# A change to a kernel

A Trainium2 kernel in Tile. Each change is traced through the code before it is run; then its result is given, and at the end why.

## The inputs

From the reference program:

~~~python
kernel_name = 'mk_cond_seq_d4_seqx_r4_95fc21'
~~~

The reference program's inputs, by name, type and shape:

~~~text
x: float32 [8, 512, 256]
itok_B_34_63: int32 [8]
fside_Bx16xSxS_0: float32 [8, 16, 512, 512]
itok_B_0_15: int32 [8]
condB_theta: float32 [8]
condB_phi: float32 [8]
mask_Bx1xSxS_bk0: bool [8, 1, 512, 512]
L0_cond_W_ada: float32 [256, 512]
L0_cond_b_ada: float32 [512]
L0_cond_Wq: float32 [256, 256]
L0_cond_bq: float32 [256]
L0_cond_Wk: float32 [256, 256]
L0_cond_bk: float32 [256]
L0_cond_Wv: float32 [256, 256]
L0_cond_bv: float32 [256]
L0_cond_Wo: float32 [256, 256]
L0_cond_bo: float32 [256]
L0_cond_W1: float32 [256, 1024]
L0_cond_b1: float32 [1024]
L0_cond_W2: float32 [1024, 256]
L0_cond_b2: float32 [256]
L0_cond_g2: float32 [256]
L0_cond_beta2: float32 [256]
L1_cond_down_W: float32 [64, 256]
L1_cond_down_b: float32 [64]
L1_cond_up_W: float32 [256, 64]
L1_cond_up_b: float32 [256]
L1_cond_expert_W: float32 [16, 64, 64]
L1_cond_expert_b: float32 [16, 64]
L1_cond_domain_emb: float32 [16, 64]
L1_cond_ln_gamma: float32 [256]
L1_cond_ln_beta: float32 [256]
L3_cond_down_W: float32 [64, 256]
L3_cond_down_b: float32 [64]
L3_cond_up_W: float32 [256, 64]
L3_cond_up_b: float32 [256]
L3_cond_expert_W: float32 [16, 64, 64]
L3_cond_expert_b: float32 [16, 64]
L3_cond_domain_emb: float32 [16, 64]
L3_cond_ln_gamma: float32 [256]
L3_cond_ln_beta: float32 [256]
~~~

## The kernel

This version passes the check below.

~~~python
from contextlib import ExitStack
import numpy as np
import concourse.bass as bass
import concourse.tile as tile
from concourse import mybir
from concourse.masks import make_identity
from concourse._compat import with_exitstack
F32 = mybir.dt.float32
BF16 = mybir.dt.bfloat16
I32 = mybir.dt.int32
U32 = mybir.dt.uint32
AF = mybir.ActivationFunctionType
ALU = mybir.AluOpType
AX = mybir.AxisListType
P = 128
B, S, D, H, HD, FF = 8, 512, 256, 16, 16, 1024
NT = S // P
NC = D // P
NG = H // 4
NF = FF // P
A, E = 64, 16
A1 = A + 1
AW = A + 2
EPS = 1e-5
MASKED = -1e30
ROUND = 12582912.0
TWO_PI_HI = 6.28125
TWO_PI_LO = 0.0019353071795864769
PI_IN = 3.1415925
C_BQ, C_BK, C_B1, C_G2, C_BETA2, C_DB, C_FREQ, N_COLS = 0, 4, 8, 16, 18, 20, 22, 23
R_ADA, R_BV, R_BO, R_B2, R_UPB, R_GAM, R_BET, N_ROWS = 0, 2, 3, 4, 5, 7, 9, 11
@with_exitstack
def conditioned_sequence_kernel(
    ctx: ExitStack,
    tc: tile.TileContext,
    x: bass.AP,
    bias: bass.AP,
    mask: bass.AP,
    steps: bass.AP,
    domain: bass.AP,
    angles: bass.AP,
    cols_in: bass.AP,
    rows_in: bass.AP,
    w_ada: bass.AP,
    w_q: bass.AP,
    w_k: bass.AP,
    w_v: bass.AP,
    w_o: bass.AP,
    w_1: bass.AP,
    w_2: bass.AP,
    down_w: bass.AP,
    up_w: bass.AP,
    experts: bass.AP,
    out: bass.AP,
):
    nc = tc.nc
    PSUM = bass.MemoryType.PSUM
    const = ctx.enter_context(tc.tile_pool(name="const", bufs=1))
    seq = ctx.enter_context(tc.tile_pool(name="seq", bufs=2))
    att = ctx.enter_context(tc.tile_pool(name="att", bufs=2))
    small = ctx.enter_context(tc.tile_pool(name="small", bufs=4))
    ps_sc = ctx.enter_context(tc.tile_pool(name="ps_sc", bufs=4, space=PSUM))
    ps_pt = ctx.enter_context(tc.tile_pool(name="ps_pt", bufs=2, space=PSUM))
    ps_bg = ctx.enter_context(tc.tile_pool(name="ps_bg", bufs=2, space=PSUM))
    ctx.enter_context(tc.manual_schedule(engines={mybir.EngineType.PE}))
    def load_x(b):
        res = seq.tile([P, NT, D], F32, tag="res", name=f"res_{b}", bufs=3)
        nc.sync.dma_start(res, x[b].rearrange("(t p) d -> p t d", p=P))
        return res
    def load_mask(b):
        m8 = seq.tile([P, NT, S], mybir.dt.uint8, tag="m8", name=f"m8_{b}", bufs=1)
        nc.sync.dma_start(m8, mask[b].rearrange("(t p) k -> p t k", p=P))
        return m8
    def load_bias(u):
        b, g, qt = u
        t = att.tile([P, 4, S], F32, tag="bias", name=f"bias_{b}_{g}_{qt}", bufs=2)
        nc.sync.dma_start(
            t,
            bias[b, 4 * g : 4 * g + 4, qt * P : (qt + 1) * P, :].rearrange("h p k -> p h k"),
        )
        return t
    cols = const.tile([P, N_COLS], F32, tag="cols", name="cols")
    nc.sync.dma_start(cols, cols_in)
    steps_i = const.tile([P, B], I32, tag="steps_i", name="steps_i")
    nc.sync.dma_start(steps_i, steps.partition_broadcast(P))
    ang = const.tile([P, 3 * B], F32, tag="ang", name="ang")
    nc.sync.dma_start(ang[:, B:], angles.partition_broadcast(P))
    dom_i = const.tile([A, B], I32, tag="dom_i", name="dom_i")
    nc.sync.dma_start(dom_i, domain.partition_broadcast(A))
    res_first = load_x(0)
    first = att.tile([P, 3, NC, 2 * D], F32, tag="pT", name="first_weights")
    nc.scalar.dma_start(first[:, 0], w_ada.rearrange("(c p) n -> p c n", p=P))
    nc.scalar.dma_start(first[:, 1], w_q.rearrange("(c p) n -> p c n", p=P))
    nc.scalar.dma_start(first[:, 2], w_k.rearrange("(c p) n -> p c n", p=P))
    b_ada = const.tile([B, 2, D], F32, tag="b_ada", name="b_ada")
    nc.sync.dma_start(
        b_ada.rearrange("p r d -> p (r d)"), rows_in[: 2 * D].partition_broadcast(B)
    )
    bqk2 = const.tile([P, 8], F32, tag="bqk2", name="bqk2")
    nc.gpsimd.memset(bqk2, 0.0)
    for j in range(4):
        nc.sync.dma_start(bqk2[32 * j + HD : 32 * j + 32, :], cols_in[32 * j : 32 * j + HD, 0:8])
    rows3 = const.tile([P, 3, D], F32, tag="rows3", name="rows3")
    nc.sync.dma_start(
        rows3.rearrange("p r d -> p (r d)"),
        rows_in[R_BV * D : (R_B2 + 1) * D].partition_broadcast(P),
    )
    wv = const.tile([P, NC, D], F32, tag="wv", name="wv")
    nc.scalar.dma_start(wv, w_v.rearrange("(c p) n -> p c n", p=P))
    m8_first = load_mask(0)
    wo = const.tile([P, NC, D], F32, tag="wo", name="wo")
    wo_rows = w_o.rearrange("(c m e) n -> m e c n", c=NC, e=32)
    for m in range(8):
        nc.scalar.dma_start(wo[HD * m : HD * (m + 1)], wo_rows[m, :HD])
    w1 = const.tile([P, NC, FF], F32, tag="w1", name="w1")
    nc.scalar.dma_start(w1, w_1.rearrange("(c p) n -> p c n", p=P))
    w2 = const.tile([P, NF, D], F32, tag="w2", name="w2")
    nc.scalar.dma_start(w2, w_2.rearrange("(c p) n -> p c n", p=P))
    rows4 = const.tile([P, 4, D], F32, tag="rows4", name="rows4")
    nc.scalar.dma_start(
        rows4.rearrange("p r d -> p (r d)"),
        rows_in[R_GAM * D : (R_BET + 2) * D].partition_broadcast(P),
    )
    wd = const.tile([P, 2, NC, A], F32, tag="wd", name="wd")
    nc.scalar.dma_start(wd, down_w.rearrange("l (c p) a -> p l c a", p=P))
    wu = const.tile([A1, 2, D], F32, tag="wu", name="wu")
    nc.scalar.dma_start(wu[:A], up_w.rearrange("l a d -> a l d"))
    nc.scalar.dma_start(
        wu[A:A1].rearrange("p l d -> p (l d)"), rows_in[None, R_UPB * D : (R_UPB + 2) * D]
    )
    ident = const.tile([P, P], F32, tag="ident", name="ident")
    make_identity(nc, ident)
    ident16 = const.tile([P, P], BF16, tag="ident16", name="ident16")
    nc.vector.tensor_copy(ident16, ident)
    neg_half = const.tile([P, NT], F32, tag="neg_half", name="neg_half")
    nc.gpsimd.memset(neg_half, -0.5)
    halves = const.tile([P, 2], F32, tag="halves", name="halves")
    id4 = ident.rearrange("p (j u d) -> p u j d", u=2, d=HD)
    for u in range(2):
        nc.vector.tensor_reduce(halves[:, u : u + 1], id4[:, u], AX.XY, ALU.add)
    nc.vector.tensor_scalar(halves, halves, 1.0 / float(np.sqrt(HD)), None, ALU.mult)
    bk = const.tile([P, NC], F32, tag="bk", name="bk")
    nc.vector.tensor_tensor(
        bk,
        cols[:, C_BK : C_BK + NG].rearrange("p (c u) -> p c u", u=2)[:, :, 0],
        bqk2[:, 4:8].rearrange("p (c u) -> p c u", u=2)[:, :, 1],
        ALU.add,
    )
    wq = const.tile([P, NC, NC, P], F32, tag="wq", name="wq")
    wk = const.tile([P, NC, NC, P], F32, tag="wk", name="wk")
    for n, w in ((1, wq), (2, wk)):
        for k in range(NC):
            for c in range(NC):
                src = first[:, n, k, c * 2 * P : (c + 1) * 2 * P]
                src = src.rearrange("p (u j e) -> p u j e", u=2, e=32)[:, :, :, :HD]
                dst = w[:, k, c, :].rearrange("p (j u d) -> p u j d", u=2, d=HD)
                nc.gpsimd.tensor_copy(dst, src)
    v_pads = []
    for i in range(2):
        v_pad = const.tile([P, NT, H, 32], F32, tag=f"v_pad{i}", name=f"v_pad{i}")
        nc.gpsimd.memset(v_pad, 0.0)
        nc.gpsimd.memset(v_pad[:, :, :, HD : HD + 1], 1.0)
        v_pads.append(v_pad)
    hids = []
    for l in range(2):
        hid = const.tile([A1, S], F32, tag=f"hid{l}", name=f"hid{l}")
        nc.gpsimd.memset(hid[A:A1, :], 1.0)
        hids.append(hid)
    BV, BO, B2 = 0, 1, 2
    def row_nt(t, r):
        return t[:, r : r + 1, :].to_broadcast([P, NT, D])
    nc.vector.tensor_scalar(b_ada[:, 0, :], b_ada[:, 0, :], 1.0, None, ALU.add)
    b1s = const.tile([P, NF], F32, tag="b1s", name="b1s")
    nc.vector.tensor_scalar(b1s, cols[:, C_B1 : C_B1 + NF], 0.851, None, ALU.mult)
    stepf = small.tile([P, B], F32, tag="stepf", name="stepf", bufs=1)
    nc.vector.tensor_copy(stepf, steps_i)
    nc.vector.tensor_scalar(
        ang[:, :B], stepf, 40.0, cols[:, C_FREQ : C_FREQ + 1], ALU.mult, ALU.mult
    )
    turns = small.tile([P, 3 * B], F32, tag="turns", name="turns", bufs=1)
    nc.vector.tensor_scalar(turns, ang, float(1.0 / (2.0 * np.pi)), None, ALU.mult)
    nc.vector.tensor_scalar(turns, turns, ROUND, ROUND, ALU.add, ALU.subtract)
    red = small.tile([P, 3 * B], F32, tag="red", name="red", bufs=1)
    nc.vector.scalar_tensor_tensor(red, turns, -TWO_PI_HI, ang, ALU.mult, ALU.add)
    nc.vector.scalar_tensor_tensor(red, turns, -TWO_PI_LO, red, ALU.mult, ALU.add)
    nc.vector.tensor_scalar(red, red, PI_IN, -PI_IN, ALU.min, ALU.max)
    sn = const.tile([P, 3 * B], F32, tag="sn", name="sn")
    nc.scalar.activation(sn, red, AF.Sin)
    cs = const.tile([P, 3 * B], F32, tag="cs", name="cs")
    nc.scalar.activation(cs, red, AF.Sin, scale=0.5)
    nc.vector.tensor_tensor(cs, cs, cs, ALU.mult)
    nc.vector.tensor_scalar(cs, cs, -2.0, 1.0, ALU.mult, ALU.add)
    emb = const.tile([P, NC, B], F32, tag="emb", name="emb")
    for c, t in enumerate((sn, cs)):
        sg = small.tile([P, B], F32, tag="sg", name=f"sg_{c}", bufs=2)
        nc.scalar.activation(sg, t[:, :B], AF.Sigmoid)
        nc.vector.tensor_tensor(emb[:, c, :], sg, t[:, :B], ALU.mult)
    ps = ps_bg.tile([B, 2 * D], F32, tag="bg", name="p_ada")
    for c in range(NC):
        nc.tensor.matmul(
            ps, emb[:, c, :], first[:, 0, c, :], start=(c == 0), stop=(c == NC - 1)
        )
    ada = const.tile([B, 2 * D], F32, tag="ada", name="ada")
    nc.vector.tensor_tensor(ada, ps, b_ada.rearrange("p r d -> p (r d)"), ALU.add)
    ada_rows = tc.dram_tile([B, 2 * D], F32, name="ada_rows")
    nc.sync.dma_start(ada_rows, ada)
    rc = const.tile([P, B, 4], F32, tag="rc", name="rc")
    rs = const.tile([P, B, 4], F32, tag="rs", name="rs")
    for j in range(2):
        a = slice((j + 1) * B, (j + 2) * B)
        for i in range(2):
            nc.vector.tensor_copy(rc[:, :, 2 * j + i], cs[:, a])
        nc.vector.tensor_copy(rs[:, :, 2 * j], sn[:, a])
        nc.vector.tensor_scalar(rs[:, :, 2 * j + 1], sn[:, a], -1.0, None, ALU.mult)
    def layernorm(dst, src, name):
        st = small.tile([P, NT, 6], F32, tag="st", name=f"st_{name}", bufs=2)
        mv = small.tile([P, NT, 2], F32, tag="mv", name=f"mv_{name}", bufs=2)
        for t in range(NT):
            nc.vector.bn_stats(st[:, t, :], src[:, t, :])
            nc.vector.bn_aggr(mv[:, t, :], st[:, t, :])
        rstd = small.tile([P, NT], F32, tag="rstd", name=f"rstd_{name}", bufs=2)
        nc.gpsimd.tensor_scalar(rstd, mv[:, :, 1], EPS, 1.0, ALU.add, ALU.mult)
        nc.gpsimd.tensor_tensor(rstd, rstd, neg_half, ALU.pow)
        for t in range(NT):
            nc.vector.tensor_scalar(
                dst[:, t, :], src[:, t, :], mv[:, t, 0:1], rstd[:, t : t + 1],
                ALU.subtract, ALU.mult,
            )
    def transposed(dst, src, name, scale=None, shift=None):
        for c in range(NC):
            ps = ps_bg.tile([P, S], F32, tag="bg", name=f"pT_{name}_{c}")
            for t in range(NT):
                nc.tensor.transpose(
                    ps[:, t * P : (t + 1) * P], src[:, t, c * P : (c + 1) * P], ident
                )
            if scale is None:
                nc.scalar.copy(dst[:, c, :], ps)
            else:
                nc.vector.tensor_scalar(
                    dst[:, c, :], ps, cols[:, scale + c : scale + c + 1],
                    cols[:, shift + c : shift + c + 1], ALU.mult, ALU.add,
                )
            yield 0.44, (1 if c == NC - 1 else 0)
    def new_xT(name):
        return seq.tile([P, NC, S], F32, tag="xT", name=f"xT_{name}", bufs=2)
    def token_matmuls(name, pairs, width, done):
        for t2 in range(NT // 2):
            ps = ps_bg.tile([P, 2, width], F32, tag="bg", name=f"p_{name}_{t2}")
            cost = 0.0
            for i in range(2):
                terms = pairs(2 * t2 + i)
                for n, (lhsT, rhs) in enumerate(terms):
                    nc.tensor.matmul(
                        ps[:, i, :], lhsT, rhs, start=(n == 0), stop=(n == len(terms) - 1)
                    )
                    cost += 0.43
            done(slice(2 * t2, 2 * t2 + 2), ps)
            yield cost, 0
    state = {}
    def prepare(b, res=None, m8=None):
        res = load_x(b) if res is None else res
        m8 = load_mask(b) if m8 is None else m8
        mod = seq.tile([P, 2, D], F32, tag="mod", name=f"mod_{b}", bufs=1)
        nc.sync.dma_start(
            mod.rearrange("p r d -> p (r d)"), ada_rows[b].partition_broadcast(P)
        )
        neg = seq.tile([P, NT, S], BF16, tag="neg", name=f"neg_{b}")
        nc.vector.tensor_scalar(neg, m8, MASKED, None, ALU.mult)
        yield 0.0, 1
        layernorm(res, res, f"in_{b}")
        yield 0.0, 1
        nc.gpsimd.tensor_tensor(
            res, res, mod[:, 0:1, :].to_broadcast([P, NT, D]), ALU.mult
        )
        nc.gpsimd.tensor_tensor(res, res, mod[:, 1:2, :].to_broadcast([P, NT, D]), ALU.add)
        yield 0.0, 6
        xT = new_xT(f"in_{b}")
        yield from transposed(xT, res, f"in_{b}")
        nc.gpsimd.tensor_tensor(res, res, row_nt(rows3, BO), ALU.add)
        qz = seq.tile([P, 2, NC, S], F32, tag="qz", name=f"qz_{b}")
        kT = seq.tile([P, NC, S], F32, tag="kT", name=f"kT_{b}")
        for c in range(NC):
            ps = ps_bg.tile([P, S], F32, tag="bg", name=f"p_q_{b}_{c}")
            for k in range(NC):
                nc.tensor.matmul(
                    ps, wq[:, k, c, :], xT[:, k, :], start=(k == 0), stop=(k == NC - 1)
                )
            for u in range(2):
                bcol = cols[:, C_BQ + 2 * c : C_BQ + 2 * c + 1] if u == 0 else (
                    bqk2[:, 2 * c + 1 : 2 * c + 2]
                )
                nc.vector.tensor_scalar(
                    qz[:, u, c, :], ps, bcol, halves[:, u : u + 1], ALU.add, ALU.mult
                )
            yield 1.72, 0
            ps = ps_bg.tile([P, S], F32, tag="bg", name=f"p_k_{b}_{c}")
            for k in range(NC):
                nc.tensor.matmul(
                    ps, wk[:, k, c, :], xT[:, k, :], start=(k == 0), stop=(k == NC - 1)
                )
            nc.scalar.activation(kT[:, c, :], ps, AF.Identity, bias=bk[:, c : c + 1])
            yield 1.72, 0
        v_pad = v_pads[b % 2]
        bv = rows3[:, BV, :].rearrange("p (h d) -> p h d", h=H)
        def add_bv(ts, ps):
            for i in range(2):
                nc.vector.tensor_tensor(
                    v_pad[:, ts.start + i, :, :HD],
                    ps[:, i, :].rearrange("p (h d) -> p h d", h=H), bv, ALU.add,
                )
        yield from token_matmuls(
            f"v_{b}",
            lambda t: [(xT[:, c, t * P : (t + 1) * P], wv[:, c, :]) for c in range(NC)],
            D, add_bv,
        )
        state[b] = (res, neg, qz, kT, v_pad)
    def scores(u, bias_t):
        b, g, qt = u
        c, par = divmod(g, 2)
        _, neg, qz, kT, _ = state[b]
        n = f"{b}_{g}_{qt}"
        qs = slice(qt * P, (qt + 1) * P)
        tiles = []
        for j in range(4):
            sc = ps_sc.tile([P, S], F32, tag="sc", name=f"sc_{n}_{j}")
            nc.tensor.matmul(sc, ident16, neg[:, qt, :], start=True, stop=False)
            tiles.append(sc)
        for j in range(4):
            strip = slice(32 * j, 32 * j + 32)
            nc.tensor.matmul(
                tiles[j], qz[strip, par, c, qs], kT[strip, c, :], start=False, stop=True
            )
        low = small.tile([P, 4], F32, tag="low", name=f"low_{n}")
        dif = []
        for j in range(4):
            d = att.tile([P, S], F32, tag="dif", name=f"dif_{n}_{j}", bufs=8)
            nc.vector.tensor_tensor_reduce(
                d, tiles[j], bias_t[:, j, :], -1.0, 3.0e38, ALU.add, ALU.min, low[:, j : j + 1]
            )
            nc.gpsimd.tensor_scalar(d, d, -1.0, low[:, j : j + 1], ALU.mult, ALU.add)
            dif.append(d)
        return dif
    def turned(u, dif, pT, heads):
        b, g, qt = u
        qs = slice((qt % 2) * P, (qt % 2 + 1) * P)
        for j in heads:
            ps = ps_pt.tile([P, NT, P], F32, tag="pt", name=f"pt_{b}_{g}_{qt}_{j}")
            for kc in range(NT):
                nc.tensor.transpose(ps[:, kc, :], dif[j][:, kc * P : (kc + 1) * P], ident)
            nc.scalar.activation(pT[:, :, j, qs], ps, AF.Exp)
    def values(u, pT):
        b, g, qt = u
        half = qt // 2
        v_pad = state[b][4]
        n = f"{b}_{g}_{half}"
        if g == 0 and half == 0:
            live[b] = seq.tile([P, NT, H, HD], F32, tag="ctx", name=f"ctx_{b}", bufs=1)
        pv = ps_bg.tile([P, 2 * P], F32, tag="bg", name=f"pv_{n}")
        for kc in range(NT):
            for j in range(4):
                nc.tensor.matmul(
                    pv[32 * j : 32 * j + 32, :], v_pad[:, kc, 4 * g + j, :], pT[:, kc, j, :],
                    start=(kc == 0), stop=(kc == NT - 1),
                )
        sb = small.tile([P, 2 * P], F32, tag="pvs", name=f"pvs_{n}", bufs=2)
        nc.scalar.copy(sb, pv)
        return sb
    def normalised(u, sb):
        b, g, qt = u
        half = qt // 2
        n = f"{b}_{g}_{half}"
        ps = ps_bg.tile([P, 2, 4, 32], F32, tag="bg", name=f"pc_{n}")
        for i in range(2):
            nc.tensor.transpose(
                ps[:, i].rearrange("p j e -> p (j e)"), sb[:, i * P : (i + 1) * P], ident
            )
        inv = small.tile([P, 2, 4], F32, tag="inv", name=f"inv_{n}", bufs=2)
        nc.vector.reciprocal(inv, ps[:, :, :, HD])
        nc.vector.tensor_tensor(
            live[b][:, 2 * half : 2 * half + 2, 4 * g : 4 * g + 4, :], ps[:, :, :, :HD],
            inv.unsqueeze(3).to_broadcast([P, 2, 4, HD]), ALU.mult,
        )
    live = {}
    def project(b, res):
        c_rows = live.pop(b).rearrange("p t h d -> p t (h d)")
        cT = new_xT(f"ctx_{b}")
        yield from transposed(cT, c_rows, f"ctx_{b}")
        def add(ts, ps):
            nc.vector.tensor_tensor(res[:, ts, :], ps, res[:, ts, :], ALU.add)
        yield from token_matmuls(
            f"o_{b}",
            lambda t: [(cT[:, c, t * P : (t + 1) * P], wo[:, c, :]) for c in range(NC)],
            D, add,
        )
    def feed_forward(b, res):
        hat = seq.tile([P, NT, D], F32, tag="tmp", name=f"hat_{b}", bufs=1)
        layernorm(hat, res, f"ff_{b}")
        nc.gpsimd.tensor_tensor(res, res, row_nt(rows3, B2), ALU.add)
        yield 0.0, 4
        hT = new_xT(f"ff_{b}")
        yield from transposed(hT, hat, f"ff_{b}", C_G2, C_BETA2)
        for half in range(2):
            hs = slice(half * 2 * P, (half + 1) * 2 * P)
            gT = seq.tile([P, NF, 2 * P], F32, tag="gT", name=f"gT_{b}_{half}", bufs=1)
            for f2 in range(NF // 2):
                ps = ps_bg.tile([P, 2, 2 * P], F32, tag="bg", name=f"p_h_{b}_{half}_{f2}")
                sg = seq.tile([P, 2, 2 * P], F32, tag="sig", name=f"sig_{b}_{half}_{f2}", bufs=1)
                for i in range(2):
                    f = 2 * f2 + i
                    for c in range(NC):
                        nc.tensor.matmul(
                            ps[:, i, :], w1[:, c, f * P : (f + 1) * P], hT[:, c, hs],
                            start=(c == 0), stop=(c == NC - 1),
                        )
                for i in range(2):
                    f = 2 * f2 + i
                    nc.scalar.activation(
                        sg[:, i, :], ps[:, i, :], AF.Tanh, bias=b1s[:, f : f + 1], scale=0.851
                    )
                nc.gpsimd.tensor_scalar(sg, sg, 0.5, 0.5, ALU.mult, ALU.add)
                for i in range(2):
                    f = 2 * f2 + i
                    nc.vector.scalar_tensor_tensor(
                        gT[:, f, :], ps[:, i, :], cols[:, C_B1 + f : C_B1 + f + 1], sg[:, i, :],
                        ALU.add, ALU.mult,
                    )
                yield 1.72, 0
            yield 0.0, 1
            ps = ps_bg.tile([P, 2, D], F32, tag="bg", name=f"p_f_{b}_{half}")
            for i in range(2):
                for f in range(NF):
                    nc.tensor.matmul(
                        ps[:, i, :], gT[:, f, i * P : (i + 1) * P], w2[:, f, :],
                        start=(f == 0), stop=(f == NF - 1),
                    )
                    if f % 4 == 3:
                        yield 1.72, 0
            ts = slice(2 * half, 2 * half + 2)
            nc.vector.tensor_tensor(res[:, ts, :], ps, res[:, ts, :], ALU.add)
        yield 0.0, 1
    def adapter(b, l, res):
        xT = new_xT(f"ad{l}_{b}")
        yield from transposed(xT, res, f"ad{l}_{b}")
        ps = ps_bg.tile([A1, D], F32, tag="bg", name=f"p_eu{l}_{b}")
        nc.tensor.matmul(ps, ewT[l][:, b, :], wu[:, l, :], start=True, stop=True)
        eu = seq.tile([A1, D], F32, tag="eu", name=f"eu{l}_{b}", bufs=1)
        nc.vector.tensor_copy(eu, ps)
        ps = ps_bg.tile([A, S], F32, tag="bg", name=f"p_d{l}_{b}")
        for c in range(NC):
            nc.tensor.matmul(ps, wd[:, l, c, :], xT[:, c, :], start=(c == 0), stop=(c == NC - 1))
        hid = hids[l]
        nc.scalar.activation(hid[:A, :], ps, AF.Gelu, bias=cols[:A, C_DB + l : C_DB + l + 1])
        yield 2.15, 2
        def add(ts, ps):
            nc.vector.tensor_tensor(res[:, ts, :], ps, res[:, ts, :], ALU.add)
        yield from token_matmuls(
            f"u{l}_{b}", lambda t: [(hid[:, t * P : (t + 1) * P], eu)], D, add
        )
        layernorm(res, res, f"ad{l}_{b}")
        nc.gpsimd.tensor_tensor(res, res, row_nt(rows4, l), ALU.mult)
        nc.gpsimd.tensor_tensor(res, res, row_nt(rows4, 2 + l), ALU.add)
        yield 0.0, 1
    def rotate(b, res):
        tmp = seq.tile([P, NT, D], F32, tag="tmp", name=f"rot_{b}", bufs=1)
        n4 = NT * D // 4
        xv = res.rearrange("p t (g e) -> p (t g) e", e=4)
        tv = tmp.rearrange("p t (g e) -> p (t g) e", e=4)
        xs = res.rearrange("p t (g u v) -> p (t g) u v", u=2, v=2)
        tsw = tmp.rearrange("p t (g u v) -> p (t g) u v", u=2, v=2)
        rs2 = rs[:, b : b + 1, :].rearrange("p o (u v) -> p o u v", v=2)
        for v in range(2):
            nc.gpsimd.tensor_tensor(
                tsw[:, :, :, v], xs[:, :, :, 1 - v],
                rs2[:, :, :, v].to_broadcast([P, n4, 2]), ALU.mult,
            )
        nc.gpsimd.tensor_tensor(xv, xv, rc[:, b : b + 1, :].to_broadcast([P, n4, 4]), ALU.mult)
        nc.gpsimd.tensor_tensor(xv, xv, tv, ALU.add)
        yield 0.0, 10
    def finish(b):
        res = state[b][0]
        yield from project(b, res)
        yield from feed_forward(b, res)
        yield from adapter(b, 0, res)
        yield from rotate(b, res)
        yield from adapter(b, 1, res)
        nc.gpsimd.dma_start(out[b].rearrange("(t p) d -> p t d", p=P), res)
    ewT = []
    def gather_experts():
        domf = small.tile([A, B], F32, tag="domf", name="domf", bufs=1)
        nc.vector.tensor_copy(domf, dom_i)
        clip = small.tile([A, B], F32, tag="clip", name="clip", bufs=1)
        nc.vector.tensor_scalar(clip, domf, 0.0, float(E - 1), ALU.max, ALU.min)
        valid = const.tile([A, B], F32, tag="valid", name="valid")
        nc.vector.tensor_tensor(valid, domf, clip, ALU.is_equal)
        invalid = const.tile([A, B], F32, tag="invalid", name="invalid")
        nc.vector.tensor_scalar(invalid, valid, -1.0, 1.0, ALU.mult, ALU.add)
        part_i = small.tile([A, 1], I32, tag="part_i", name="part_i", bufs=1)
        nc.gpsimd.iota(part_i, pattern=[[0, 1]], base=0, channel_multiplier=1)
        part = small.tile([A, 1], F32, tag="part", name="part", bufs=1)
        nc.vector.tensor_copy(part, part_i)
        offs = const.tile([A, B], U32, tag="offs", name="offs")
        nc.vector.tensor_scalar(offs, clip, float(A), part, ALU.mult, ALU.add)
        for l in range(2):
            raw = seq.tile([A, B, AW], F32, tag="tmp", name=f"ew{l}", bufs=1)
            for b in range(B):
                nc.gpsimd.indirect_dma_start(
                    out=raw[:, b, :],
                    out_offset=None,
                    in_=experts[l],
                    in_offset=bass.IndirectOffsetOnAxis(ap=offs[:, b : b + 1], axis=0),
                )
            w = raw[:, :, :A]
            nc.vector.tensor_tensor(w, w, valid.unsqueeze(2).to_broadcast([A, B, A]), ALU.mult)
            keep = seq.tile([A, B, A], F32, tag="sig", name=f"keep{l}", bufs=1)
            for b in range(B):
                nc.vector.tensor_scalar(
                    keep[:, b, :], ident[:A, :A], invalid[:, b : b + 1], None, ALU.mult
                )
            nc.vector.tensor_tensor(w, w, keep, ALU.add)
            t = const.tile([A1, B, A1], F32, tag=f"ewT{l}", name=f"ewT{l}")
            nc.gpsimd.memset(t[A:A1], 0.0)
            nc.gpsimd.memset(t[A:A1, :, A:A1], 1.0)
            nc.vector.tensor_tensor(raw[:, :, A], raw[:, :, A], valid, ALU.mult)
            nc.vector.tensor_tensor(t[:A, :, A], raw[:, :, A], raw[:, :, A + 1], ALU.add)
            ps = ps_bg.tile([A, B, A], F32, tag="bg", name=f"p_ew{l}")
            for b in range(B):
                nc.tensor.transpose(ps[:, b, :], raw[:, b, :A], ident[:A, :A])
            nc.vector.tensor_copy(t[:A, :, :A], ps)
            ewT.append(t)
            yield 0.9, 6
    class Others:
        def __init__(self, gens, per_slot):
            self.gens = [[g, 0] for g in gens]
            self.per_slot, self.slot, self.due, self.put = per_slot, 0, 0.0, 0.0
        def fill(self):
            self.slot += 1
            self.due += self.per_slot
            while self.put < self.due:
                for entry in self.gens:
                    if entry[1] <= self.slot:
                        break
                else:
                    return
                got = next(entry[0], None)
                if got is None:
                    self.gens.remove(entry)
                else:
                    self.put += got[0]
                    entry[1] = self.slot + got[1]
        def flush(self):
            while self.gens:
                entry = self.gens[0]
                if next(entry[0], None) is None:
                    self.gens.remove(entry)
    for _ in prepare(0, res_first, m8_first):
        pass
    units = [(b, g, qt) for b in range(B) for g in range(NG) for qt in range(NT)]
    per_batch = NG * NT
    other = Others([prepare(1), gather_experts()], 0.9)
    difs, pTs, sums = {}, {}, {}
    for n in range(len(units) + 4):
        u = units[n] if n < len(units) else None
        if u is not None:
            if n and n % per_batch == 0:
                other.flush()
            difs[n] = scores(u, load_bias(u))
        other.fill()
        if 0 <= n - 1 < len(units):
            b, g, qt = units[n - 1]
            if qt % 2 == 0:
                pTs[(b, g, qt // 2)] = att.tile(
                    [P, NT, 4, 2 * P], F32, tag="pT", name=f"pT_{b}_{g}_{qt // 2}"
                )
            pT = pTs[(b, g, qt // 2)]
            turned(units[n - 1], difs[n - 1], pT, (0, 1))
        other.fill()
        if 0 <= n - 1 < len(units):
            turned(units[n - 1], difs.pop(n - 1), pT, (2, 3))
        other.fill()
        m = n - 2
        if 0 <= m < len(units) and units[m][2] % 2 == 1:
            b, g, qt = units[m]
            sums[m] = values(units[m], pTs.pop((b, g, qt // 2)))
        m = n - 3
        if 0 <= m < len(units) and units[m][2] % 2 == 1:
            normalised(units[m], sums.pop(m))
            if (m + 1) % per_batch == 0:
                b = units[m][0]
                other.flush()
                other = Others([finish(b)] + ([prepare(b + 2)] if b + 2 < B else []), 1.05)
        other.fill()
    other.flush()
def _laid_out(i):
    f = np.float32
    asf = {k: np.asarray(v) for k, v in i.items()}
    def heads_padded(w):
        p = np.zeros((w.shape[0], H, 32), f)
        p[:, :, :HD] = w.reshape(w.shape[0], H, HD)
        return p.reshape(w.shape[0], H * 32)
    def as_cols(v):
        return v.reshape(-1, P).T
    def padded(v):
        p = np.zeros((P, 1), f)
        p[: v.shape[0], 0] = v
        return p
    L0 = {k[8:]: v for k, v in asf.items() if k.startswith("L0_cond_")}
    Ls = [
        {k[8:]: v for k, v in asf.items() if k.startswith(f"L{n}_cond_")} for n in (1, 3)
    ]
    half = D // 2
    freqs = np.exp(np.arange(half, dtype=f) * f(-np.log(10000.0) / (half - 1))).astype(f)
    cols = np.concatenate(
        [
            as_cols(heads_padded(L0["bq"][None])[0]),
            as_cols(heads_padded(L0["bk"][None])[0]),
            as_cols(L0["b1"]),
            as_cols(L0["g2"]),
            as_cols(L0["beta2"]),
            padded(Ls[0]["down_b"]),
            padded(Ls[1]["down_b"]),
            freqs[:, None],
        ],
        axis=1,
    )
    rows = np.concatenate(
        [L0["b_ada"], L0["bv"], L0["bo"], L0["b2"]]
        + [L[k] for k in ("up_b", "ln_gamma", "ln_beta") for L in Ls]
    )
    experts = []
    for L in Ls:
        t = np.concatenate(
            [
                L["expert_W"].transpose(0, 2, 1),
                L["expert_b"][:, :, None],
                L["domain_emb"][:, :, None],
            ],
            axis=2,
        )
        experts.append(t.reshape(E * A, AW))
    return {
        "x": asf["x"],
        "bias": asf["fside_Bx16xSxS_0"],
        "mask": asf["mask_Bx1xSxS_bk0"].reshape(B, S, S),
        "steps": asf["itok_B_34_63"],
        "domain": asf["itok_B_0_15"],
        "angles": np.concatenate([asf["condB_theta"], asf["condB_phi"]]),
        "cols": cols,
        "rows": rows,
        "w_ada": L0["W_ada"],
        "w_q": heads_padded(L0["Wq"]),
        "w_k": heads_padded(L0["Wk"]),
        "w_v": L0["Wv"],
        "w_o": heads_padded(L0["Wo"].T).T,
        "w_1": L0["W1"],
        "w_2": L0["W2"],
        "down_w": np.stack([L["down_W"].T for L in Ls]),
        "up_w": np.stack([L["up_W"].T for L in Ls]),
        "experts0": experts[0],
        "experts1": experts[1],
    }
def kernel(**inputs):
    import concourse.bacc as bacc
    from concourse.bass_utils import run_bass_kernel_spmd
    nc = bacc.Bacc("TRN2", target_bir_lowering=False, num_devices=1)
    arrays, args = {}, {}
    for name, a in _laid_out(inputs).items():
        a = np.ascontiguousarray(a)
        arrays[f"in_{name}"] = a
        args[name] = nc.dram_tensor(
            f"in_{name}", a.shape, mybir.dt.from_np(a.dtype), kind="ExternalInput"
        ).ap()
    out = nc.dram_tensor("out", (B, S, D), F32, kind="ExternalOutput").ap()
    experts = [args.pop("experts0"), args.pop("experts1")]
    with tile.TileContext(nc) as tc:
        conditioned_sequence_kernel(tc, *args.values(), experts, out)
    r = run_bass_kernel_spmd(nc, [arrays], core_ids=[0])
    return r.results[0]["out"]
~~~

## The check

Each version is built for the chip and then run in the instruction-level simulator with its race detector on. The run must end, and the outputs must be finite and agree with the reference within bounds. A version can fail by a data race, a semaphore race, a deadlock, NaN or inf, wrong values, a read of memory that it has not written, or a refusal by the build. The simulator fills memory that was never written with NaN and refuses most reads of bytes that still belong to an earlier tile. Tile gives a tile its slot at its first write; tiles of one tag take their slots in the order in which the code first writes them, while other ready work may be reordered; a deadlock over slots is found when the kernel is built.

## Change 1, to the kernel above

~~~diff
--- before.py
+++ after.py
@@ -18,6 +18,7 @@
 NC = D // P
 NG = H // 4
 NF = FF // P
+NK = S // 32
 A, E = 64, 16
 A1 = A + 1
 AW = A + 2
@@ -60,8 +61,7 @@
     att = ctx.enter_context(tc.tile_pool(name="att", bufs=2))
     small = ctx.enter_context(tc.tile_pool(name="small", bufs=4))
     ps_sc = ctx.enter_context(tc.tile_pool(name="ps_sc", bufs=4, space=PSUM))
-    ps_pt = ctx.enter_context(tc.tile_pool(name="ps_pt", bufs=2, space=PSUM))
-    ps_bg = ctx.enter_context(tc.tile_pool(name="ps_bg", bufs=2, space=PSUM))
+    ps_bg = ctx.enter_context(tc.tile_pool(name="ps_bg", bufs=4, space=PSUM))
     ctx.enter_context(tc.manual_schedule(engines={mybir.EngineType.PE}))
     def load_x(b):
         res = seq.tile([P, NT, D], F32, tag="res", name=f"res_{b}", bufs=3)
@@ -88,11 +88,11 @@
     dom_i = const.tile([A, B], I32, tag="dom_i", name="dom_i")
     nc.sync.dma_start(dom_i, domain.partition_broadcast(A))
     res_first = load_x(0)
-    first = att.tile([P, 3, NC, 2 * D], F32, tag="pT", name="first_weights")
+    first = att.tile([P, 3, NC, 2 * D], F32, tag="pT", name="first_weights", bufs=3)
     nc.scalar.dma_start(first[:, 0], w_ada.rearrange("(c p) n -> p c n", p=P))
     nc.scalar.dma_start(first[:, 1], w_q.rearrange("(c p) n -> p c n", p=P))
     nc.scalar.dma_start(first[:, 2], w_k.rearrange("(c p) n -> p c n", p=P))
-    b_ada = const.tile([B, 2, D], F32, tag="b_ada", name="b_ada")
+    b_ada = seq.tile([B, 2, D], F32, tag="sig", name="b_ada", bufs=1)
     nc.sync.dma_start(
         b_ada.rearrange("p r d -> p (r d)"), rows_in[: 2 * D].partition_broadcast(B)
     )
@@ -155,17 +155,19 @@
                 src = src.rearrange("p (u j e) -> p u j e", u=2, e=32)[:, :, :, :HD]
                 dst = w[:, k, c, :].rearrange("p (j u d) -> p u j d", u=2, d=HD)
                 nc.gpsimd.tensor_copy(dst, src)
-    v_pads = []
+    v_reps = []
     for i in range(2):
-        v_pad = const.tile([P, NT, H, 32], F32, tag=f"v_pad{i}", name=f"v_pad{i}")
-        nc.gpsimd.memset(v_pad, 0.0)
-        nc.gpsimd.memset(v_pad[:, :, :, HD : HD + 1], 1.0)
-        v_pads.append(v_pad)
-    hids = []
-    for l in range(2):
-        hid = const.tile([A1, S], F32, tag=f"hid{l}", name=f"hid{l}")
-        nc.gpsimd.memset(hid[A:A1, :], 1.0)
-        hids.append(hid)
+        v_rep = const.tile([P, NK, HD + 1, 4], F32, tag=f"v_rep{i}", name=f"v_rep{i}")
+        nc.gpsimd.memset(v_rep[:, :, HD, :], 1.0)
+        v_reps.append(v_rep)
+    hid = const.tile([A1, S], F32, tag="hid", name="hid")
+    nc.gpsimd.memset(hid[A:A1, :], 1.0)
+    bqh = const.tile([P, 2, NC], F32, tag="bqh", name="bqh")
+    for u, src in enumerate((cols[:, C_BQ : C_BQ + NG], bqk2[:, :4])):
+        nc.vector.tensor_scalar(
+            bqh[:, u], src.rearrange("p (c u) -> p c u", u=2)[:, :, u], halves[:, u : u + 1],
+            None, ALU.mult,
+        )
     BV, BO, B2 = 0, 1, 2
     def row_nt(t, r):
         return t[:, r : r + 1, :].to_broadcast([P, NT, D])
@@ -200,7 +202,7 @@
         nc.tensor.matmul(
             ps, emb[:, c, :], first[:, 0, c, :], start=(c == 0), stop=(c == NC - 1)
         )
-    ada = const.tile([B, 2 * D], F32, tag="ada", name="ada")
+    ada = seq.tile([B, 2 * D], F32, tag="vc", name="ada", bufs=1)
     nc.vector.tensor_tensor(ada, ps, b_ada.rearrange("p r d -> p (r d)"), ALU.add)
     ada_rows = tc.dram_tile([B, 2 * D], F32, name="ada_rows")
     nc.sync.dma_start(ada_rows, ada)
@@ -222,7 +224,7 @@
         nc.gpsimd.tensor_scalar(rstd, mv[:, :, 1], EPS, 1.0, ALU.add, ALU.mult)
         nc.gpsimd.tensor_tensor(rstd, rstd, neg_half, ALU.pow)
         for t in range(NT):
-            nc.vector.tensor_scalar(
+            nc.gpsimd.tensor_scalar(
                 dst[:, t, :], src[:, t, :], mv[:, t, 0:1], rstd[:, t : t + 1],
                 ALU.subtract, ALU.mult,
             )
@@ -236,9 +238,9 @@
             if scale is None:
                 nc.scalar.copy(dst[:, c, :], ps)
             else:
-                nc.vector.tensor_scalar(
-                    dst[:, c, :], ps, cols[:, scale + c : scale + c + 1],
-                    cols[:, shift + c : shift + c + 1], ALU.mult, ALU.add,
+                nc.scalar.activation(
+                    dst[:, c, :], ps, AF.Identity, bias=cols[:, shift + c : shift + c + 1],
+                    scale=cols[:, scale + c : scale + c + 1],
                 )
             yield 0.44, (1 if c == NC - 1 else 0)
     def new_xT(name):
@@ -256,7 +258,11 @@
                     cost += 0.43
             done(slice(2 * t2, 2 * t2 + 2), ps)
             yield cost, 0
-    state = {}
+    state, masks, negs = {}, {}, {}
+    def negative(b, qt):
+        t = seq.tile([P, S], BF16, tag=f"neg{qt}", name=f"neg_{b}_{qt}", bufs=1)
+        nc.gpsimd.tensor_scalar(t, masks[b][:, qt, :], MASKED, None, ALU.mult)
+        negs[(b, qt)] = t
     def prepare(b, res=None, m8=None):
         res = load_x(b) if res is None else res
         m8 = load_mask(b) if m8 is None else m8
@@ -264,8 +270,7 @@
         nc.sync.dma_start(
             mod.rearrange("p r d -> p (r d)"), ada_rows[b].partition_broadcast(P)
         )
-        neg = seq.tile([P, NT, S], BF16, tag="neg", name=f"neg_{b}")
-        nc.vector.tensor_scalar(neg, m8, MASKED, None, ALU.mult)
+        masks[b] = m8
         yield 0.0, 1
         layernorm(res, res, f"in_{b}")
         yield 0.0, 1
@@ -286,11 +291,9 @@
                     ps, wq[:, k, c, :], xT[:, k, :], start=(k == 0), stop=(k == NC - 1)
                 )
             for u in range(2):
-                bcol = cols[:, C_BQ + 2 * c : C_BQ + 2 * c + 1] if u == 0 else (
-                    bqk2[:, 2 * c + 1 : 2 * c + 2]
-                )
-                nc.vector.tensor_scalar(
-                    qz[:, u, c, :], ps, bcol, halves[:, u : u + 1], ALU.add, ALU.mult
+                nc.scalar.activation(
+                    qz[:, u, c, :], ps, AF.Identity, bias=bqh[:, u, c : c + 1],
+                    scale=halves[:, u : u + 1],
                 )
             yield 1.72, 0
             ps = ps_bg.tile([P, S], F32, tag="bg", name=f"p_k_{b}_{c}")
@@ -300,30 +303,44 @@
                 )
             nc.scalar.activation(kT[:, c, :], ps, AF.Identity, bias=bk[:, c : c + 1])
             yield 1.72, 0
-        v_pad = v_pads[b % 2]
-        bv = rows3[:, BV, :].rearrange("p (h d) -> p h d", h=H)
+        bv = rows3[:, BV, :].rearrange("p (g j d) -> p g d j", g=NG, j=4)
+        v_rows = tc.dram_tile([S, D], F32, name=f"v_rows_{b}")
         def add_bv(ts, ps):
+            vc = seq.tile([P, 2, NG, HD, 4], F32, tag="vc", name=f"vc_{b}_{ts.start}", bufs=1)
             for i in range(2):
                 nc.vector.tensor_tensor(
-                    v_pad[:, ts.start + i, :, :HD],
-                    ps[:, i, :].rearrange("p (h d) -> p h d", h=H), bv, ALU.add,
+                    vc[:, i], ps[:, i, :].rearrange("p (g j d) -> p g d j", g=NG, j=4), bv,
+                    ALU.add,
                 )
+            nc.sync.dma_start(
+                v_rows.rearrange("(t p) f -> p t f", p=P)[:, ts, :],
+                vc.rearrange("p t g d j -> p t (g d j)"),
+            )
         yield from token_matmuls(
             f"v_{b}",
             lambda t: [(xT[:, c, t * P : (t + 1) * P], wv[:, c, :]) for c in range(NC)],
             D, add_bv,
         )
-        state[b] = (res, neg, qz, kT, v_pad)
+        state[b] = (res, v_rows, qz, kT)
+    def load_values(b, g):
+        v_rep = v_reps[(b * NG + g) % 2]
+        src = state[b][1].rearrange("(m k) (g f) -> k m g f", k=32, g=NG)
+        for a in range(4):
+            nc.sync.dma_start(
+                v_rep[32 * a : 32 * a + 32, :, :HD, :].rearrange("p m d j -> p m (d j)"),
+                src[:, :, g, :],
+            )
+        return v_rep
     def scores(u, bias_t):
         b, g, qt = u
         c, par = divmod(g, 2)
-        _, neg, qz, kT, _ = state[b]
+        _, _, qz, kT = state[b]
         n = f"{b}_{g}_{qt}"
         qs = slice(qt * P, (qt + 1) * P)
         tiles = []
         for j in range(4):
             sc = ps_sc.tile([P, S], F32, tag="sc", name=f"sc_{n}_{j}")
-            nc.tensor.matmul(sc, ident16, neg[:, qt, :], start=True, stop=False)
+            nc.tensor.matmul(sc, ident16, negs[(b, qt)], start=True, stop=False)
             tiles.append(sc)
         for j in range(4):
             strip = slice(32 * j, 32 * j + 32)
@@ -331,54 +348,55 @@
                 tiles[j], qz[strip, par, c, qs], kT[strip, c, :], start=False, stop=True
             )
         low = small.tile([P, 4], F32, tag="low", name=f"low_{n}")
-        dif = []
+        d = att.tile([P, 4, S], F32, tag="dif", name=f"dif_{n}")
         for j in range(4):
-            d = att.tile([P, S], F32, tag="dif", name=f"dif_{n}_{j}", bufs=8)
             nc.vector.tensor_tensor_reduce(
-                d, tiles[j], bias_t[:, j, :], -1.0, 3.0e38, ALU.add, ALU.min, low[:, j : j + 1]
-            )
-            nc.gpsimd.tensor_scalar(d, d, -1.0, low[:, j : j + 1], ALU.mult, ALU.add)
-            dif.append(d)
-        return dif
-    def turned(u, dif, pT, heads):
-        b, g, qt = u
-        qs = slice((qt % 2) * P, (qt % 2 + 1) * P)
-        for j in heads:
-            ps = ps_pt.tile([P, NT, P], F32, tag="pt", name=f"pt_{b}_{g}_{qt}_{j}")
-            for kc in range(NT):
-                nc.tensor.transpose(ps[:, kc, :], dif[j][:, kc * P : (kc + 1) * P], ident)
-            nc.scalar.activation(pT[:, :, j, qs], ps, AF.Exp)
-    def values(u, pT):
-        b, g, qt = u
-        half = qt // 2
-        v_pad = state[b][4]
-        n = f"{b}_{g}_{half}"
-        if g == 0 and half == 0:
+                d[:, j, :], tiles[j], bias_t[:, j, :], -1.0, 3.0e38, ALU.add, ALU.min,
+                low[:, j : j + 1],
+            )
+            nc.scalar.activation(
+                d[:, j, :], d[:, j, :], AF.Exp, bias=low[:, j : j + 1], scale=-1.0
+            )
+        return d
+    def turned(u, d, pT):
+        qt = u[2]
+        for half in range(2):
+            ks = slice(half * S // 2, (half + 1) * S // 2)
+            nc.vector.transpose(
+                pT[half][:, :, :, qt, :].rearrange("p j m q -> p (j m) q"), d[:, :, ks]
+            )
+    def values(b, g, pT, v_rep):
+        n = f"{b}_{g}"
+        if g == 0:
             live[b] = seq.tile([P, NT, H, HD], F32, tag="ctx", name=f"ctx_{b}", bufs=1)
-        pv = ps_bg.tile([P, 2 * P], F32, tag="bg", name=f"pv_{n}")
-        for kc in range(NT):
-            for j in range(4):
-                nc.tensor.matmul(
-                    pv[32 * j : 32 * j + 32, :], v_pad[:, kc, 4 * g + j, :], pT[:, kc, j, :],
-                    start=(kc == 0), stop=(kc == NT - 1),
-                )
-        sb = small.tile([P, 2 * P], F32, tag="pvs", name=f"pvs_{n}", bufs=2)
-        nc.scalar.copy(sb, pv)
+        pvs = [ps_bg.tile([P, NT, 32], F32, tag="bg", name=f"pv_{n}_{a}") for a in range(4)]
+        for m in range(NK):
+            half, mm = divmod(m, NK // 2)
+            for a in range(4):
+                strip = slice(32 * a, 32 * a + 32)
+                for j in range(4):
+                    nc.tensor.matmul(
+                        pvs[a][32 * j : 32 * j + HD + 1].rearrange("p t q -> p (t q)"),
+                        v_rep[strip, m, :, j],
+                        pT[half][strip, j, mm].rearrange("p t q -> p (t q)"),
+                        start=(m == 0), stop=(m == NK - 1),
+                    )
+        sb = small.tile([P, NT, 4, 32], F32, tag="pvs", name=f"pvs_{n}", bufs=1)
+        for a in range(4):
+            nc.scalar.copy(sb[:, :, a, :], pvs[a])
         return sb
-    def normalised(u, sb):
-        b, g, qt = u
-        half = qt // 2
-        n = f"{b}_{g}_{half}"
-        ps = ps_bg.tile([P, 2, 4, 32], F32, tag="bg", name=f"pc_{n}")
-        for i in range(2):
+    def normalised(b, g, sb):
+        ps = ps_bg.tile([P, NT, 4, 32], F32, tag="bg", name=f"pc_{b}_{g}")
+        for t in range(NT):
             nc.tensor.transpose(
-                ps[:, i].rearrange("p j e -> p (j e)"), sb[:, i * P : (i + 1) * P], ident
-            )
-        inv = small.tile([P, 2, 4], F32, tag="inv", name=f"inv_{n}", bufs=2)
+                ps[:, t].rearrange("p j e -> p (j e)"),
+                sb[:, t].rearrange("p a q -> p (a q)"), ident,
+            )
+        inv = small.tile([P, NT, 4], F32, tag="inv", name=f"inv_{b}_{g}", bufs=2)
         nc.vector.reciprocal(inv, ps[:, :, :, HD])
         nc.vector.tensor_tensor(
-            live[b][:, 2 * half : 2 * half + 2, 4 * g : 4 * g + 4, :], ps[:, :, :, :HD],
-            inv.unsqueeze(3).to_broadcast([P, 2, 4, HD]), ALU.mult,
+            live[b][:, :, 4 * g : 4 * g + 4, :], ps[:, :, :, :HD],
+            inv.unsqueeze(3).to_broadcast([P, NT, 4, HD]), ALU.mult,
         )
     live = {}
     def project(b, res):
@@ -392,6 +410,7 @@
             lambda t: [(cT[:, c, t * P : (t + 1) * P], wo[:, c, :]) for c in range(NC)],
             D, add,
         )
+    opened = [False]
     def feed_forward(b, res):
         hat = seq.tile([P, NT, D], F32, tag="tmp", name=f"hat_{b}", bufs=1)
         layernorm(hat, res, f"ff_{b}")
@@ -434,6 +453,7 @@
                         start=(f == 0), stop=(f == NF - 1),
                     )
                     if f % 4 == 3:
+                        opened[0] = i == 0 or f < NF - 1
                         yield 1.72, 0
             ts = slice(2 * half, 2 * half + 2)
             nc.vector.tensor_tensor(res[:, ts, :], ps, res[:, ts, :], ALU.add)
@@ -444,11 +464,10 @@
         ps = ps_bg.tile([A1, D], F32, tag="bg", name=f"p_eu{l}_{b}")
         nc.tensor.matmul(ps, ewT[l][:, b, :], wu[:, l, :], start=True, stop=True)
         eu = seq.tile([A1, D], F32, tag="eu", name=f"eu{l}_{b}", bufs=1)
-        nc.vector.tensor_copy(eu, ps)
+        nc.scalar.copy(eu, ps)
         ps = ps_bg.tile([A, S], F32, tag="bg", name=f"p_d{l}_{b}")
         for c in range(NC):
             nc.tensor.matmul(ps, wd[:, l, c, :], xT[:, c, :], start=(c == 0), stop=(c == NC - 1))
-        hid = hids[l]
         nc.scalar.activation(hid[:A, :], ps, AF.Gelu, bias=cols[:A, C_DB + l : C_DB + l + 1])
         yield 2.15, 2
         def add(ts, ps):
@@ -547,6 +566,9 @@
                 else:
                     self.put += got[0]
                     entry[1] = self.slot + got[1]
+        def close(self):
+            while opened[0]:
+                self.put += next(self.gens[0][0])[0]
         def flush(self):
             while self.gens:
                 entry = self.gens[0]
@@ -554,40 +576,47 @@
                     self.gens.remove(entry)
     for _ in prepare(0, res_first, m8_first):
         pass
+    for qt in range(NT):
+        negative(0, qt)
     units = [(b, g, qt) for b in range(B) for g in range(NG) for qt in range(NT)]
     per_batch = NG * NT
-    other = Others([prepare(1), gather_experts()], 0.9)
-    difs, pTs, sums = {}, {}, {}
-    for n in range(len(units) + 4):
+    other = Others([prepare(1), gather_experts()], 1.2)
+    difs, pTs, v_groups, sums = {}, {}, {}, {}
+    for n in range(len(units) + 5):
         u = units[n] if n < len(units) else None
         if u is not None:
+            b, g, qt = u
             if n and n % per_batch == 0:
                 other.flush()
             difs[n] = scores(u, load_bias(u))
+            if qt == 0:
+                v_groups[(b, g)] = load_values(b, g)
+            if g == NG - 1 and b + 1 < B:
+                negative(b + 1, qt)
         other.fill()
         if 0 <= n - 1 < len(units):
             b, g, qt = units[n - 1]
-            if qt % 2 == 0:
-                pTs[(b, g, qt // 2)] = att.tile(
-                    [P, NT, 4, 2 * P], F32, tag="pT", name=f"pT_{b}_{g}_{qt // 2}"
-                )
-            pT = pTs[(b, g, qt // 2)]
-            turned(units[n - 1], difs[n - 1], pT, (0, 1))
+            if qt == 0:
+                pTs[(b, g)] = [
+                    att.tile(
+                        [P, 4, NK // 2, NT, 32], F32, tag="pT", name=f"pT_{b}_{g}_{h}", bufs=3
+                    )
+                    for h in range(2)
+                ]
+            turned(units[n - 1], difs.pop(n - 1), pTs[(b, g)])
+        m = n - 2
+        if 0 <= m < len(units) and units[m][2] == NT - 1:
+            b, g, _ = units[m]
+            other.close()
+            sums[m] = values(b, g, pTs.pop((b, g)), v_groups.pop((b, g)))
         other.fill()
-        if 0 <= n - 1 < len(units):
-            turned(units[n - 1], difs.pop(n - 1), pT, (2, 3))
-        other.fill()
-        m = n - 2
-        if 0 <= m < len(units) and units[m][2] % 2 == 1:
-            b, g, qt = units[m]
-            sums[m] = values(units[m], pTs.pop((b, g, qt // 2)))
         m = n - 3
-        if 0 <= m < len(units) and units[m][2] % 2 == 1:
-            normalised(units[m], sums.pop(m))
+        if 0 <= m < len(units) and units[m][2] == NT - 1:
+            b, g, _ = units[m]
+            normalised(b, g, sums.pop(m))
             if (m + 1) % per_batch == 0:
-                b = units[m][0]
                 other.flush()
-                other = Others([finish(b)] + ([prepare(b + 2)] if b + 2 < B else []), 1.05)
+                other = Others([finish(b)] + ([prepare(b + 2)] if b + 2 < B else []), 1.4)
         other.fill()
     other.flush()
 def _laid_out(i):
~~~

### Trace

1. Hunks in order.
- `NK = 16`.
- `ps_pt` goes; `ps_bg` grows to 4 slots; PSUM is 4 + 4 banks.
- `first` takes `bufs=3` on tag "pT"; `b_ada` moves to tag "sig", `ada` to tag "vc".
- `v_pad` becomes `v_rep` [128, 16, 17, 4]; one `hid`; new `bqh`.
- The last `layernorm` op moves to GpSimd; `transposed`, `qz` and `eu` evacuations move to ScalarE.
- `negative` writes per-`qt` tags `neg0..3`, one slot each.
- V goes through `vc`, DRAM `v_rows` and `load_values`.
- `scores` makes one `d` [128, 4, 512] and exponentiates in place.
- `turned` uses `nc.vector.transpose`.
- `values` opens four "bg" tiles `pvs[a]` and fills `sb` [128, 4, 4, 32].
- `normalised` covers all four token tiles.
- `opened`, `close` and the main loop are reworked.

2. Which PSUM bytes does `values` write? The output is `pvs[a][32 * j : 32 * j + HD + 1]`, with `v_rep[strip, m, :, j]` as stationary operand, 32 rows by 17 columns. For j=0 that is partitions 0..16, j=1 32..48, j=2 64..80, j=3 96..112, the same for m=0, 8 and 15 and every a. Partitions 17..31, 49..63, 81..95 and 113..127 of each `pvs[a]` get no matmul write. The Trainium skill, "PSUM — Partial Sum Buffer", states that `first_mm` clears bits only, and that the inactive partitions of a written quadrant keep their data. In the passing code `v_pad` had 32 columns, zeroed by `memset(v_pad, 0.0)`, and `pv[32 * j : 32 * j + 32, :]` covered all 128 partitions. That cover is removed, and no memset of `pvs` replaces it.

3. Which bytes are read? `nc.scalar.copy(sb[:, :, a, :], pvs[a])` reads all 128 partitions by 128 fp32 columns (512 bytes). Per tile, 60 partitions were never written under the name `pv_{n}_{a}`. The first call is at n=5 (m=3, unit (0,0,3)). By then "bg" has served `p_ada`, two `pT_in_0`, four q/k tiles and two `p_v_0` tiles, nine in all over four slots, most of them full [128, 512]. Partitions 17..31 of the slot under `pv_0_0_0` therefore hold an earlier tile's bytes. The check refuses a copy's read of bytes that belong to an earlier tile. This holds on every schedule.

4. Would the result survive otherwise? `normalised` transposes `sb[:, t]`, so the stale partitions become columns e=17..31 of `ps`, and only `ps[:, :, :, HD]` and `ps[:, :, :, :HD]` are used. Numerically harmless, but the read in step 3 comes first and is the refused one.

5. Does SBUF fit? Bytes per partition.
- const: cols 96, steps_i 32, ang 96, dom_i 32, bqk2 32, rows3 3072, wv 2048, wo 2048, w1 8192, w2 8192, rows4 4096, wd 1024, wu 2048, ident 512, ident16 256, neg_half, halves, bk 96, wq and wk 4096, v_rep 2×4352 = 8704, hid 2048, bqh 32, b1s 32, sn and cs 192, emb 64, rc and rs 256, valid, invalid, offs 96, ewT 2×2080 = 4160: 51,552.
- seq: res 12288, m8 2048, sig 2048, vc 2048, mod 2048, neg 4096, xT 8192, qz 16384, kT 8192, ctx 4096, tmp 4096, gT 8192, eu 1024: 74,752.
- att: bias 16384, pT 3×16384 = 49152, dif 16384: 81,920.
- small: pvs 2048 plus about 1,200 (st 192, mv 64, rstd 64, low 128, inv 128, turns and red 192, stepf, sg, domf, clip, part 224 gives 992): 3,040.
The total is 211,264. The Trainium skill, "SBUF — State Buffer", gives about 208 KiB usable. The margin is about 1,500 bytes, if padding is 32 bytes per partition. It fits narrowly.

6. Do four "bg" slots deadlock at `values`? All four `pvs` are needed together, since the m loop interleaves a. The only tile held across a yield is `p_f`. For i=0, `opened[0]` is True at f=3 and f=7; for i=1, f=3 it is True; at i=1, f=7 it is False, and the generator yields before `nc.vector.tensor_tensor(res[:, ts, :], ps, ...)`. `close` stops there, with the reader of `p_f` not yet traced. The matmuls of `p_f` are all ahead of `values` on TensorE. The reader is on VectorE, depends only on `p_f` and `res`, and other ready work may be reordered, so the slot can be freed while `pv_..._3` waits. It closes only through that reordering; a build deadlock remains possible.

7. Do three "pT" slots suffice? At n=5, `turned` of unit (0,1,0) writes both halves of the new pair before `values(0,0)` is traced. The old pair holds two slots, the new half 0 takes the third, and half 1 needs the release of `pT_0_0_0`, whose readers are the m=0..7 matmuls. Those need `v_rep`, `pT` of (0,0) and four "bg" slots. A "bg" reader on VectorE traced earlier, such as `add_bv`, precedes the blocked transpose. On TensorE `scores(5)` precedes `values` and needs "sc" slots, freed by the reduces of unit 4, whose `d` exists already. No cycle appears at this trip.

8. Masks and shared tags. `negative(1, qt)` runs at n=12..15, after the last `scores` reading `negs[(0, qt)]`, and `masks[1]` is set at the first step of `prepare(1)` at n=0. `m8_2` is loaded after n=18, when `m8_1` is finished. `b_ada` is last read by the `ada` add, `ada` by the DMA to `ada_rows`, both before `keep0` and `vc_0_0` are written. `v_reps` alternate: `load_values(0,2)` at n=8 overwrites `v_rep0`, after `values(0,0)` at n=5 in trace order.

9. Layout. The Trainium skill, "VectorE: DVE Perf Modes", states that the VectorE transpose works on 32×32 blocks: partition 32a+k of `pT` holds key 32m+k for queries 32a+q, which matches `v_rep` replicated over four strips. Each row tile a has its own PSUM tile and each head j its own quadrant, so `start=(m == 0)` clears no other group. `bqh` is bias times `halves`, matching (ps+b)·h. `low` is minus the row maximum, so Exp(-d+low) is the earlier value. Whether the builder accepts the strided 3-D transpose output the Trainium skill does not say.

10. Weighing. A build refusal (space margin of about 1,500 bytes, strided transpose) or a slot deadlock through `p_f` would come earlier, but each is only possible. The copy of all 128 partitions of `pvs[a]`, of which 68 are written, is certain and is met at the first `values`, at n=5. The run is expected to stop there on a read of another tile's bytes.

Verdict before the run: it reads memory that it has not written, or goes out of bounds (chance of passing: 8 in 100).

### Result

The version read memory that it had not written, or went out of bounds.

~~~text
RuntimeError: Attempt to read data for psum tensor pv_0_0_0_645 (id: 44) accessed memory that's potentially conflicting with
  - p_q_1_1_556 (line 288, id: 32)
~~~

## Trying a fix

Steps 2 and 3 found it: `pv_0_0_0_645` (id 44) is `pvs[0]` of `values(0, 0)`, copied whole although 17 partitions per quadrant were written. The earlier tenant is `p_q_1_1_556` (line 288, id 32), from `prepare(1)`, rather than a batch 0 tile.

~~~diff
--- before.py
+++ after.py
@@ -163,4 +163,6 @@
     hid = const.tile([A1, S], F32, tag="hid", name="hid")
     nc.gpsimd.memset(hid[A:A1, :], 1.0)
+    pv_sb = const.tile([P, NT, 4, 32], F32, tag="pv_sb", name="pv_sb")
+    nc.gpsimd.memset(pv_sb, 0.0)
     bqh = const.tile([P, 2, NC], F32, tag="bqh", name="bqh")
     for u, src in enumerate((cols[:, C_BQ : C_BQ + NG], bqk2[:, :4])):
@@ -382,8 +384,9 @@
                         start=(m == 0), stop=(m == NK - 1),
                     )
-        sb = small.tile([P, NT, 4, 32], F32, tag="pvs", name=f"pvs_{n}", bufs=1)
         for a in range(4):
-            nc.scalar.copy(sb[:, :, a, :], pvs[a])
-        return sb
+            for j in range(4):
+                rows = slice(32 * j, 32 * j + HD + 1)
+                nc.scalar.copy(pv_sb[rows, :, a, :], pvs[a][rows])
+        return pv_sb
     def normalised(b, g, sb):
         ps = ps_bg.tile([P, NT, 4, 32], F32, tag="bg", name=f"pc_{b}_{g}")
~~~

Each copy now reads only the 17 partitions that its matmuls wrote. The transposes still read 128 partitions of `pv_sb`, and the other 60 hold the zeros set once. Its 2,048 bytes replace those of `pvs`, so the space total stays. Tile orders the reuse as it did with one slot. The failing run was already past the build, but sixteen copies may shift the order, and a later fault in values may have been hidden. Chance of passing: 77 in 100.

The patched version passed the check.

The run confirms that the sixteen partition-limited copies and the zeroed `pv_sb` remove the read; the patched version was not run on a chip. The patch cures the fault and gives up no part of the change, only four whole-tile copies for sixteen narrow ones. `pv_sb` serves one group at a time, as the single `pvs` slot did. A stationary operand 32 columns wide in `values`, with finite extra columns, would also cover every partition, but padding both `v_rep` tiles to 32 columns adds 7,680 bytes per partition, more than the about 1,500 that step 5 leaves.

## Why change 1 failed

The rule that decides is the check's: most reads of bytes that still belong to an earlier tile are refused, this copy's among them, whatever becomes of the values later. In the original kernel the 32 columns of `v_pad` made `pv[32 * j : 32 * j + 32, :]` cover every partition, so the whole-tile copy was safe.

On a chip (not run) the stale partitions pass through a transpose into columns 17..31 of `ps`, which `normalised` never reads. The Trainium skill, "PSUM — Partial Sum Buffer", states that unwritten bytes keep readable old data, so only the checker objects.

The trace in hindsight. Steps 2 and 3 decided it. Step 3 undercounts the slot's history with "nine in all": `p_ada`, eight tiles of `prepare(0)`, `p_ew0`, `p_ew1` and all eight of `prepare(1)` make 19 before the first `pvs` tile, and four tiles back from that twentieth is `p_q_1_1`, in agreement with the message. Step 5 says "about 1,200" for the tags of `small` besides `pvs`, but its own list adds to 992, so its 3,040 and its total of 211,264 stand. Step 6 left a build deadlock open. The failing run had already reached `values`, so the space, strided-transpose and build-time deadlock doubts are settled; the patched version keeps those lines, and its `pv_sb` takes the 2,048 bytes of `pvs`. Step 8 puts the load of `m8_2` after n=18; the code issues it in the last `fill` of n=18, which is still after `negative(1, 3)` at n=15, the last reader of `m8_1`.

To carry over. When a change narrows what is written into a pooled tile, compare the bytes written with those that each reader takes, partitions included; for most reads the check wants every byte read written under the new tile's name.
